# A change to a kernel

A Trainium2 kernel in raw Bass. Each change is traced through the code before it is run; then its result is given, and at the end why.

## The inputs

The reference program's inputs, by name, type and shape:

~~~text
x: float32 [3125, 256]
src: int32 [50000]
dst: int32 [50000]
edge_weight: float32 [50000]
L0_gnn_fc_w: float32 [3, 256, 256]
L0_gnn_fc_b: float32 [3, 256]
L0_gnn_ch_w: float32 [3, 4, 64, 64]
L0_gnn_ch_b: float32 [3, 4, 64]
L0_gnn_mlp_w: float32 [256, 768]
L0_gnn_mlp_b: float32 [256]
L1_gnn_theta_w: float32 [256, 256]
L1_gnn_theta_b: float32 [256]
L1_gnn_phi_w: float32 [256, 256]
L1_gnn_phi_b: float32 [256]
L2_gnn_W: float32 [256, 256]
L2_gnn_a_left: float32 [8, 32]
L2_gnn_a_right: float32 [8, 32]
L3_gnn_thetas: float32 [3, 256, 256]
L3_gnn_phis: float32 [3, 256, 256]
L3_gnn_gammas: float32 [3, 256]
L3_gnn_betas: float32 [3, 256]
~~~

## The kernel

This version passes the check below. Parts that the changes do not touch are left out, as marked.

~~~python
import concourse.bass as bass
from concourse import mybir
from contextlib import ExitStack, contextmanager
F32 = mybir.dt.float32
BF16 = mybir.dt.bfloat16
F16 = mybir.dt.float16
I32 = mybir.dt.int32
ALU = mybir.AluOpType
ACT = mybir.ActivationFunctionType
AX = mybir.AxisListType
ds = bass.ds
P = 128
N = 3125
E = 50000
D = 256
NT = (N + P - 1) // P
NP = NT * P
LAST = N - (NT - 1) * P
GT = 4
NG = -(-E // (P * GT))
SETS = 6
DEEP = 2 * SETS
ET = NG * GT
# ... lines 24 to 27 left out
LOW = -1e38
HEADS = 8
TW = D + HEADS
RW = D + 2 * HEADS
OB = 4
BT = 2 * GT
NB = ET // BT
LO = 32
HI = -(-(N + 1) // LO)
LAYERS = 3
NODE_UNROLL = 5
EPS = 1e-5
OOB = 60000.0
class Count:
    def __init__(self, eng, sem):
        self.eng, self.sem, self.n, self.turn, self.per, self.at = eng, sem, 0, 0, 0, 0
    def inc(self, ins):
        self.n += 1
        ins.then_inc(self.sem, 1)
        return ins
# ... lines 48 to 51 left out
    def link(self, ins):
        self.inc(ins)
        self.wait()
# ... lines 55 to 62 left out
def pipelined(total, unroll, eng, *steps, flat=False, head=0):
    most = max(lead for _, lead in steps)
    turns = 0 if flat else (total - head - max(most, 3)) // unroll
    def straight(s):
        for fn, lead in steps:
            if 0 <= s + lead < total:
                fn(s + lead, (s + lead) % unroll, (s + lead) // unroll)
    for s in range(-most, head):
        straight(s)
    if turns:
        with eng.Fori(0, turns) as i:
            for j in range(unroll):
                for fn, lead in steps:
                    fn(i * unroll + (head + j + lead), (j + lead) % unroll, i + (head + j + lead) // unroll)
    for s in range(head + turns * unroll, total):
        straight(s)
class Gathered:
    def __init__(self, sem):
        self.sem, self.before = sem, 0
# ... lines 82 to 96 left out
        before, Stage.used = Stage.used, sorted(s.num for s in self.sems)
# ... lines 98 to 109 left out
def build(nc, a, out):
    top = ExitStack()
    Stage.used = []
    with top:
        gathered = [Gathered(top.enter_context(nc.semaphore(f"gathered_{k}"))) for k in range(DEEP)]
        tails = [Gathered(top.enter_context(nc.semaphore(f"tail_{k}"))) for k in range(GT)]
        def sb(name, shape, dt=F32):
            return top.enter_context(nc.sbuf_tensor(name, shape, dt))
        def dram(name, shape, dt=F32):
            return nc.dram_tensor(name, shape, dt).ap()
        def carve(base, *wanted):
            at, made = 0, []
# ... lines 122 to 136 left out
        X = sb("X", [P, NT, D])
        ARENA = sb("ARENA", [P, NT * 3 * RW])
        AGW_BASE = ARENA[:, 0:NT * RW]
        AGW = AGW_BASE.rearrange("p (t d) -> p t d", d=RW)
        AGG = AGW[:, :, 0:D]
# ... lines 142 to 147 left out
        G, = carve(GBASE, ((SETS * GT, TW), F32))
# ... lines 149 to 164 left out
        NST, LOWE = sb("NST", [P, ET]), sb("LOWE", [P, ET])
# ... lines 166 to 171 left out
        before = sb("before", [P, P])
        upto = sb("upto", [P, P])
        iota_b = sb("iota_b", [P, P], BF16)
        iota_h = sb("iota_h", [P, ET], F16)
        GW = sb("GW", [P, LAYERS, 2, D])
        GB = sb("GB", [P, LAYERS, D])
        TURNED = sb("TURNED", [P, (3 * LAYERS + 3) * 2 * D])
        MW, TH1, DF1, W2, TH3, DF3 = carve(TURNED, ((LAYERS, 2, D), F32), *[((2, D), F32)] * 3, *[((LAYERS, 2, D), F32)] * 2)
        WA = sb("WA", [P, 2, 2 * HEADS])
        CHB, MB = sb("CHB", [P, LAYERS, D]), sb("MB", [P, D])
        B1 = sb("B1", [P, D])
        GAMT, BETT = sb("GAMT", [P, 2 * LAYERS]), sb("BETT", [P, 2 * LAYERS])
        DSTF, WE = sb("DSTF", [P, ET]), sb("WE", [P, ET])
        SRCI, BYSRC = sb("SRCI", [P, ET], I32), sb("BYSRC", [P, ET], I32)
        pos = BYSRC[:, :].bitcast(F32)
        dkey_hi = pos
        norm_out, norm_in = sb("norm_out", [P, NT]), sb("norm_in", [P, NT])
# ... lines 189 to 193 left out
        T = dram("table", [NP, D])
# ... lines 195 to 200 left out
        PRC, PAC = (rows[0:EP, :].rearrange("(p c) d -> p c d", c=CHAIN) for rows in (PR, PA))
        count_src, start_src = sb("count_src", [HI, LO]), sb("start_src", [HI, LO])
        count_dst, start_dst, small = (v[0:HI] for v in carve(ROWSUMS, ((LO,), F32), ((LO,), F32), ((LO + 2,), F32)))
        pick, rows_of = sb("pick", [HI, NT]), sb("rows_of", [HI, 4])
        START, CNT, HAS, LASTE, T1, T2_, T3 = range(7)
        CHUNKS = [slice(k, k + NODE_UNROLL) for k in range(0, NT - NODE_UNROLL, NODE_UNROLL)] + [slice(NT - NODE_UNROLL, NT - 1), slice(NT - 1, NT)]
        def one_hot(eng, dst, key, t, n, width):
            return eng.tensor_tensor(dst, key[:, ds(t, n)].unsqueeze(2).broadcast_to([P, n, width]),
                                     iota_b[:, 0:width].unsqueeze(1).broadcast_to([P, n, width]), ALU.is_equal)
        def one_hot_pairs(eng, dst, key, t, n, width, iota2):
            shape = [P, n // 2, width, 2]
            return eng.tensor_tensor(dst, key[:, ds(t, n)].rearrange("p (a b) -> p a b", b=2).unsqueeze(2).broadcast_to(shape),
                                     iota2[:, 0:width, :].unsqueeze(1).broadcast_to(shape), ALU.is_equal)
# ... lines 214 to 216 left out
        def setup():
            whole, part = E // CHAIN, E % CHAIN
            zero, misc, iota2, dst_i, brow_f = carve(
                TURNED, ((4 * ET,), F32), ((2 * RW + 2,), F32), ((HI, 2), BF16), ((ET,), I32), ((P + 1,), F32))
            sent, low_sent = misc[0:1, 0:RW], misc[0:1, RW:RW + D]
            prev_i, prev_f = misc[:, 2 * RW:2 * RW + 1].bitcast(I32), misc[:, 2 * RW + 1:2 * RW + 2]
            pads = slice(P - 32, P)
            key_tmp, iota_i, fc, ch, fcb, fcb_wide, hot, added, XT, TMP, spread, iota_pi = carve(
                WORK, ((2, ET), I32), ((ET,), I32), ((LAYERS * 2, D), F32), ((LAYERS * 2, D), F32), ((LAYERS * 2,), F32),
                ((LAYERS * 2, P), F32), ((2 * HB * (HI + LO),), BF16), ((HB, LO), F32), ((NODE_UNROLL, D), F32),
                ((NODE_UNROLL, D), F32), ((P,), F32), ((1,), I32))
# ... lines 228 to 234 stand in the diff
                         "hot", "made", "held", "summed", "wide", "gw_made", "gw_moved", "chain",
                         "spread", "picked", "rooted", "masks", "xturned", "xt", "product", "scaled", "done", "stored", "row_stored")
                (zeroed, filled, prev_in, padded, blank, src_in, dst_in, w_in, gcn_in, x_in, rest_in, cast_dst,
                 hot_sem, made, held, summed, wide, gw_made, gw_moved, chain,
                 spread_sem, picked, rooted, masks, xturned, xt, product, scaled, done, stored, row_stored) = (st.sem(n) for n in names)
                cols = st.stack.enter_context(nc.psum_tensor("set_cols", [P, 3, 512], F32))
                wide_ps = st.stack.enter_context(nc.psum_tensor("set_wide", [P, 4, 512], F32))
                picked_ps = st.stack.enter_context(nc.psum_tensor("set_pick", [P, 512], F32))
                block = st.block()
                @block.gpsimd
                def _(eng):
                    eng.memset(ident[:, :], 0.0).then_inc(zeroed, 1)
                    eng.memset(ones[:, :], 1.0).then_inc(zeroed, 1)
                    eng.iota(iota_i[:, :], pattern=[[1, ET]], base=0, channel_multiplier=0).then_inc(zeroed, 1)
                    eng.iota(iota_pi, pattern=[[0, 1]], base=0, channel_multiplier=1).then_inc(zeroed, 1)
                    eng.memset(ch, 0.0).then_inc(blank, 1)
                    eng.memset(X[:, NT - 1, :], 0.0).then_inc(blank, 1)
# ... lines 252 to 258 left out
                    eng.memset(spread[0:HI, 0:4 * NT], 0.0).then_inc(zeroed, 1)
                    eng.wait_ge(zeroed, 5)
                    eng.affine_select(out=spread[0:HI, 0:4 * NT], in_=spread[0:HI, 0:4 * NT], compare_op=ALU.not_equal, fill=1.0,
# ... lines 262 to 264 left out
                    eng.memset(low_sent, LOW).then_inc(zeroed, 1)
                    eng.wait_ge(zeroed, 8)
                    eng.memset(sent[0:1, D + HEADS:RW], LOW).then_inc(zeroed, 1)
                    eng.memset(added[0:HI], 0.0).then_inc(summed, 1)
                    with eng.Fori(0, steps) as i:
# ... lines 270 to 273 left out
                def _(eng):
                    def edges(columns, flat, sem):
                        eng.dma_start(columns[0:whole, :], flat[0:whole * CHAIN].rearrange("(p t) -> p t", t=CHAIN)).then_inc(sem, 16)
                        eng.dma_start(columns[whole:whole + 1, 0:part], flat[whole * CHAIN:E].rearrange("(o t) -> o t", o=1)).then_inc(sem, 16)
                    eng.wait_ge(padded, 4)
                    edges(SRCI, a["src"], src_in)
                    edges(dst_i, a["dst"], dst_in)
                    edges(WE, a["edge_weight"], w_in)
                    with nc.allow_non_contiguous_dma("the edge in front of each chain, and a bias across the partitions"):
                        ends = a["dst"][0:whole * CHAIN].rearrange("(p t) -> p t", t=CHAIN)[:, CHAIN - 1:CHAIN]
# ... lines 284 to 298 stand in the diff
                               a["L0_gnn_ch_b"].rearrange("(o l) c d -> o (l c d)", o=1), LAYERS * D)
                    spread_row(MB[:, :], a["L0_gnn_mlp_b"].rearrange("(o d) -> o d", o=1), D)
                    spread_row(B1[:, :], a["L1_gnn_theta_b"].rearrange("(o d) -> o d", o=1), D)
                    with nc.allow_non_contiguous_dma("factors and shifts by feature down the partitions"):
                        eng.dma_start(GAMT[:, :], a["L3_gnn_gammas"].rearrange("l (k p) -> p (l k)", p=P)).then_inc(rest_in, 16)
                        eng.dma_start(BETT[:, :], a["L3_gnn_betas"].rearrange("l (k p) -> p (l k)", p=P)).then_inc(rest_in, 16)
                    eng.wait_ge(zeroed, 9)
                    eng.dma_start(flag_src.rearrange("(p c) o -> p (c o)", p=P), zero[:, 0:ET]).then_inc(row_stored, 16)
                    for h in range(2):
                        eng.dma_start(ERE.rearrange("(p c) h -> p (c h)", p=P)[:, h * 4 * ET:(h + 1) * 4 * ET], zero).then_inc(row_stored, 16)
# ... lines 309 to 322 stand in the diff
                    def count(first, turns):
                        with eng.Fori(0, turns) as i:
                            for b in range(2):
                                n = i * 2 + (first + b)
                                eng.wait_ge(held, n + 1)
                                eng.wait_ge(hot_sem, n * 2 + 2)
                                for k in range(HB):
# ... lines 330 to 339 stand in the diff
                            for k in range(2):
                                last = eng.matmul(wide_ps[:, 2, m * D:m * D + D], fc[:, 2 * l + k, m * P:m * P + P],
                                                  ch[:, 2 * l + k, :], start=k == 0, stop=k == 1)
                        last.then_inc(gw_made, 1)
                        if l:
                            eng.wait_ge(gw_moved, 2 * l)
                        for k in range(2):
# ... lines 347 to 355 stand in the diff
                            eng.wait_ge(filled, 1)
                        if t >= 3:
                            eng.wait_ge(xt, t - 2)
                        for k in range(2):
# ... lines 360 to 369 stand in the diff
                            last = eng.matmul(wide_ps[:, t % 4, 0:D], XT[:, slot, k * P:(k + 1) * P], GW[:, 0, k, :],
# ... lines 371 to 376 stand in the diff
                    eng.memset(SRCI[pads, part:ET], N).then_inc(padded, 1)
                    eng.memset(dst_i[pads, part:ET], N).then_inc(padded, 1)
                    eng.memset(WE[pads, part:ET], 0.0).then_inc(padded, 1)
                    eng.memset(prev_i, -1).then_inc(padded, 1)
                    eng.wait_ge(zeroed, 4)
                    c.inc(eng.tensor_copy(iota_p[:, :], iota_pi))
# ... lines 383 to 385 left out
                    eng.wait_ge(padded, 4)
# ... lines 387 to 390 left out
                        c.link(eng.tensor_copy(lo[:, :], key_tmp[:, 1]))
                    split(SRCI[:, :], key_hi, key_lo)
                    def hots(first, turns):
                        with eng.Fori(0, turns) as i:
                            for b in range(2):
                                n = i * 2 + (first + b)
# ... lines 397 to 407 stand in the diff
                    c.link(eng.tensor_reduce(rows_of[:, :], grid.rearrange("p t q -> p q t"), AX.X, ALU.add))
                    eng.wait_ge(summed, steps + 1)
                    c.link(eng.tensor_reduce(count_src[:, :], added[0:HI].rearrange("p t l -> p l t"), AX.X, ALU.add))
                    c.link(spread_counts(c, count_src, spread[0:HI, :].rearrange("p (q l) -> p q l", q=4)))
                    eng.sem_inc(spread_sem, 1)
# ... lines 413 to 424 stand in the diff
                    def finish(t, slot, _):
                        eng.wait_ge(scaled, t + 1)
                        eng.scalar_tensor_tensor(AGG[:, t, :], GB[:, 0, :], norm_out[:, t:t + 1], TMP[:, slot, :],
                                                 ALU.mult, ALU.add).then_inc(done, 1)
                    pipelined(NT, u, eng, (finish, 0), flat=True)
# ... lines 430 to 432 left out
                    c.link(eng.tensor_copy(brow_f, iota_i[:, 0:P + 1]))
                    c.link(eng.tensor_scalar(BROW[:, :], brow_f, float(CHAIN), float(CHAIN), ALU.mult, ALU.add))
                    c.inc(eng.tensor_scalar(key_tmp[:, 1], dst_i, LO - 1, None, ALU.bitwise_and))
                    c.link(eng.tensor_scalar(key_tmp[:, 0], dst_i, LO.bit_length() - 1, None, ALU.arith_shift_right))
                    c.inc(eng.tensor_copy(dkey_hi[:, :], key_tmp[:, 0]))
# ... lines 438 to 446 stand in the diff
                            for b in range(2):
                                n = i * 2 + (first + b)
# ... lines 449 to 468 stand in the diff
                            eng.wait_ge(rooted, 3)
# ... lines 470 to 476 stand in the diff
            c.link(c.eng.tensor_copy(chain, tmp_i))
            c.link(c.eng.scalar_tensor_tensor(place, chain, -float(CHAIN), edge, ALU.mult, ALU.add))
            c.link(c.eng.tensor_scalar(tmp, place, float(CHAIN), None, ALU.is_ge))
            c.link(c.eng.tensor_tensor(chain, chain, tmp, ALU.add))
            c.link(c.eng.scalar_tensor_tensor(place, tmp, -float(CHAIN), place, ALU.mult, ALU.add))
# ... lines 482 to 484 left out
        def node_numbers(c, w):
# ... lines 486 to 505 left out
            c.link(c.eng.tensor_scalar(ALONE[:, w, :], f[:, T1, :], -1.0, -LOW, ALU.add, ALU.mult))
# ... lines 507 to 510 left out
        def numbers_and_weights_beside(st, name):
            names = ("dhot", "dmade", "raw_in", "ph3_in", "ready", "wmade", "wmoved", "chain", "summed", "above", "spread",
                     "picked", "rooted", "over", "reached")
            (dhot, dmade, raw_in, ph3_in, ready, wmade, wmoved, chain, summed, above, spread_sem,
             picked, rooted, over, reached) = (st.sem(f"side_{n}") for n in names)
            hd = st.stack.enter_context(nc.psum_tensor(f"{name}_hd", [P, 512], F32))
            wp = st.stack.enter_context(nc.psum_tensor(f"{name}_wp", [P, 512], F32))
            dhi, dlo, spread, mlp, th1, ph1, w2, B1b, AV, th3 = carve(
                AGW_BASE, ((2, DB, HI), BF16), ((2, DB, LO), BF16), ((2, P), F32), ((2, LAYERS * D), F32),
                ((2, D), F32), ((2, D), F32), ((2, D), F32), ((D,), F32), ((2, D), F32), ((2 * LAYERS, D), F32))
            ph3 = mlp.rearrange("p m (l i) -> p (m l) i", l=LAYERS)
# ... lines 522 to 527 left out
            steps = NT // u
            def chain_step(g):
                return next(((n, w, g - g0) for n, (g0, w) in enumerate(((38, 1), (groups + 7, 0))) if 0 <= g - g0 <= steps + 2), None)
            groups = ET // DB
            TURN = 8
            turns = [(lambda m, k, l=l: mlp[:, m, l * D + k * P:l * D + k * P + P], MW[:, l]) for l in range(LAYERS)]
# ... lines 534 to 536 left out
            turns += [(lambda m, k, l=l: th3[:, 2 * l + m, k * P:k * P + P], TH3[:, l]) for l in range(LAYERS)]
# ... lines 538 to 541 left out
            def on_sync(eng):
                def loads(g, q, turn):
# ... lines 544 to 554 left out
                    if g == TURN + 8:
                        eng.wait_ge(wmoved, LAYERS)
                        eng.dma_start(ph3, a["L3_gnn_phis"].rearrange("l (m p) i -> p (l m) i", p=P)).then_inc(ph3_in, 16)
                return [], [(loads, 0)]
            def on_vector(eng):
# ... lines 560 to 564 left out
                def spread_both(n, count, start):
# ... lines 566 to 570 left out
                    eng.sem_inc(spread_sem, 1)
                def numbers(n, w):
                    eng.wait_ge(picked, n)
                    c.link(eng.tensor_copy(node_f[:, START:CNT + 1, :], wp[:, 0:2 * NT].rearrange("p (k t) -> p k t", k=2)))
                    node_numbers(c, w)
                def chains(n, w, i):
                    done = n * (steps + 1)
                    if i < steps:
                        if i == 0:
                            eng.wait_ge(wmoved, len(turns))
                        if done + i:
                            eng.wait_ge(over, done + i)
# ... lines 583 to 587 left out
                    if i == steps:
                        eng.wait_ge(over, done + steps)
# ... lines 590 to 600 left out
                    if i == steps + 2:
                        eng.wait_ge(over, done + steps + 1)
# ... lines 603 to 605 left out
                def extras(g, q, turn):
# ... lines 607 to 643 left out
                    if g == groups + 6:
                        numbers(2, 0)
                        eng.sem_inc(rooted, 1)
                    if g == groups + 8:
                        eng.wait_ge(rooted, 2)
# ... lines 649 to 655 left out
            def on_tensor(eng):
                def extras(g, q, turn):
# ... lines 658 to 667 left out
                    if g in (35, groups + 4):
                        eng.wait_ge(spread_sem, 1 if g == 35 else 2)
                        for k in range(2):
                            last = eng.matmul(wp[:, k * NT:(k + 1) * NT], spread[0:HI, k, :], pick[:, :], start=True, stop=True)
                        last.then_inc(picked, 1)
                    if chain_step(g) is not None:
                        n, w, i = chain_step(g)
                        done = n * (steps + 1)
                        if i < steps:
                            eng.wait_ge(reached, done + i + 1)
                            for j in range(u):
                                t = i * u + j
                                rows = slice(0, P if t < NT - 1 else HI * LO - (NT - 1) * P)
                                last = eng.matmul(kp[:, 0:2 * (P + 1)], onesb[rows, :], overs[rows, j, :], start=t == 0, stop=t == NT - 1)
                            last.then_inc(over, 1)
                        if i == steps + 1:
                            eng.wait_ge(reached, done + steps + 1)
# ... lines 685 to 687 left out
                    if j is not None:
                        nat = turns[j][0]
                        eng.wait_ge(raw_in, 8 * 16)
                        eng.wait_ge(ready, 2 if j >= len(turns) - LAYERS else 1)
# ... lines 692 to 698 left out
            def on_scalar(eng):
                def extras(g, q, turn):
                    j = turn_of(g - 1)
                    if j is not None:
                        eng.wait_ge(wmade, j + 1)
                        eng.activation(turns[j][1], wp[:, :].rearrange("p (k d) -> p k d", k=2), ACT.Copy).then_inc(wmoved, 1)
                    if g == groups + 7:
                        eng.wait_ge(rooted, 1)
                        eng.activation(norm_in[:, :], norm_in[:, :], ACT.Sqrt).then_inc(rooted, 1)
                return [], [(extras, 0)]
            return dict(flat=True, vector=on_vector, tensor=on_tensor, scalar=on_scalar, sync=on_sync)
        RANKS = ET // RB // 2
        def rank_beside(layer):
            first = (layer - 1) * RANKS
            steps = RANKS
            def beside(st, name):
# ... lines 715 to 720 left out
                def at(phase, fn):
# ... lines 722 to 725 left out
                def on_vector(eng):
# ... lines 727 to 731 left out
                    def places(k, b):
                        eng.wait_ge(met, k + 3)
                        for n in range(RB):
                            eng.scalar_tensor_tensor(rank_tmp[:, n, :], pb[:, n * P:(n + 1) * P], 2.0, upto[:, :],
                                                     ALU.is_equal, ALU.mult, accum_out=rank[:, 0, n:n + 1]).then_inc(passed, 1)
# ... lines 737 to 739 left out
                        eng.tensor_reduce(rank[:, 1, :], sel[:, :, :], AX.X, ALU.add).then_inc(passed, 1)
# ... lines 741 to 763 left out
                def on_scalar(eng):
                    eng.sem_inc(taken, 1)
                    def take(k, b):
                        eng.wait_ge(flipped, k + 1)
                        eng.wait_ge(met, k + 1)
                        eng.activation(rank_t[0:HI, b, 0, :], turned_hot[0:HI, 0, :], ACT.Copy)
                        eng.activation(rank_t[0:LO, b, 1, :], turned_hot[0:LO, 1, :], ACT.Copy)
                        eng.activation(rank_tf[0:HI, b, :], turned_hot[0:HI, 0, :], ACT.Copy).then_inc(taken, 1)
# ... lines 772 to 841 left out
        def node_products(name, stage, w1, out1, w2=None, out2=None, gather=None, table=None, table2=None, scatter=None, marks=None,
# ... lines 843 to 845 left out
            with Stage(nc, name) as st:
                names = ("staged", "turned", "xt", "made", "moved", "done", "chain", "passed", "stored", "selected", "crossed", "mended",
                         "ends_turned", "carried")
                staged, turned, xt, made, moved, done, chain, passed, stored, selected, crossed, mended, ends_turned, carried = (st.sem(n) for n in names)
                got = gathered[0:NT // u]
                if norm is not None:
                    added, aggregated, rooted, factors, apart = (
                        st.sem(n) for n in ("added", "aggregated", "rooted", "factors", "apart"))
# ... lines 854 to 859 left out
                if gather is not None or scatter is not None or marks is not None:
                    @block.gpsimd
                    def _(eng):
                        if gather is not None:
                            rows, index = gather
# ... lines 865 to 870 left out
                        if scatter is not None:
                            source, rows, index = scatter
                            for t in range(NT):
                                eng.wait_ge(done, u + t + 1)
# ... lines 875 to 879 left out
                def _(eng):
                    eng.sem_inc(done, u)
                    def select(t, slot, _):
                        eng.wait_ge(crossed, t + 1)
                        eng.tensor_scalar(SEL[:, slot, :], iota_b[:, :], KJ[:, crossing, ds(t, 1)], None, ALU.is_equal).then_inc(selected, 1)
# ... lines 885 to 890 left out
                    def add_up(t, slot, turn):
# ... lines 892 to 904 left out
                        eng.bn_stats(BS[:, slot, :], tile_of(X, t)).then_inc(added, 1)
# ... lines 906 to 911 left out
                    def apply(t, slot, _):
                        eng.wait_ge(rooted, t + 1)
# ... lines 914 to 919 left out
                    def ahead(t, slot, turn):
                        if gather is not None:
                            got[slot].arrived(eng, turn + 1)
                            eng.wait_ge(crossed, t + (u + 1))
                            eng.tensor_tensor(tile_of(AGG, t), xps[:, t % 2, 0:D], tile_of(AGG, t), ALU.add).then_inc(mended, 1)
# ... lines 925 to 938 left out
                def _(eng):
# ... lines 940 to 961 left out
                    def product(t, slot, _):
                        eng.wait_ge(xt, t + (u + 1))
                        eng.wait_ge(done, t + 2)
# ... lines 965 to 976 left out
                def _(eng):
                    eng.sem_inc(xt, u)
                    if crossing:
                        eng.wait_ge(ends_turned, 2)
                        eng.activation(CARRY, mps[:, 1, 0:D], ACT.Copy).then_inc(carried, 1)
                    def ahead(t, slot, _):
                        eng.wait_ge(turned, t + (u + 1))
                        eng.wait_ge(made_free, t + 1)
                        eng.activation(C[:, t, 0:D] if keep_turned else XT[:, slot, :], tps[:, t % 2, 0:D], ACT.Copy).then_inc(xt, 1)
                    def behind(t, slot, _):
                        eng.wait_ge(made, t + 1)
                        eng.wait_ge(done, t + 1)
                        eng.sem_inc(passed, 1)
                        out1(eng, t, slot, mps[:, t % 4, 0:D]).then_inc(done if out2 is None else moved, 1)
                    made_free = done
                    def square_root(t, slot, _):
                        eng.wait_ge(aggregated, t * 2 + 2)
                        eng.activation(root[:, slot:slot + 1], root[:, slot:slot + 1], ACT.Sqrt).then_inc(rooted, 1)
                    def keep(t, slot, _):
                        eng.wait_ge(factors, t * 2 + 2)
                        eng.activation(tile_of(X, t), tile_of(X, t), ACT.Identity,
                                       bias=shift[:, slot:slot + 1], scale=factor[:, slot:slot + 1]).then_inc(staged, 1)
# ... lines 999 to 1003 left out
                if tables:
                    @block.sync
                    def _(eng):
                        for at in CHUNKS:
                            eng.wait_ge(done, u + at.stop)
                            for src, dst in tables:
                                eng.dma_start(dst[at.start * P:at.stop * P, :].rearrange("(t p) d -> p t d", p=P),
                                              src[:, at, :]).then_inc(stored, 16)
                        eng.wait_ge(stored, len(CHUNKS) * 16 * len(tables))
# ... lines 1013 to 1026 left out
        def gcn_table(layer):
            def out1(eng, t, slot, ps):
                return eng.activation(TMP[:, slot, :], ps, ACT.Copy, scale=norm_out[:, ds(t, 1)])
            def out2(eng, t, slot, ps, done):
                eng.tensor_tensor(tile_of(X, t), ps[:, D:2 * D], tile_of(X, t), ALU.add)
                eng.scalar_tensor_tensor(tile_of(AGG, t), GB[:, layer, :], norm_out[:, ds(t, 1)], TMP[:, slot, :],
                                         ALU.mult, ALU.add).then_inc(done, 1)
# ... lines 1034 to 1036 left out
        def edge_pass(name, index, ops, mask, weighted, beside=nothing_beside, picks=()):
# ... lines 1038 to 1041 left out
            def slot(g, k):
                at = g % sets * GT + k
# ... lines 1044 to 1046 left out
            CH, BITS = 5, NT // 5
# ... lines 1048 to 1050 left out
            with Stage(nc, name) as st:
                got = gathered[0:sets]
                stored = [st.sem(f"stored{b}") for b in range(OB // 2)]
# ... lines 1054 to 1056 left out
                if picks:
                    keyed, laid, spread, hots, used = (st.sem(n) for n in ("keyed", "laid", "spread", "hots", "used"))
# ... lines 1059 to 1061 left out
                flat = side.get("flat", True)
# ... lines 1063 to 1066 left out
                def _(eng):
                    def store(g, q, turn):
                        if g == NG - 2:
                            eng.wait_ge(linked, g * GT + (GT + 8))
                            eng.dma_start(PRC[:, g * GT:(g + 1) * GT, :], O[:, g % OB, :, :]).then_inc(stored[g % OB // 2], 16)
                        elif g == NG - 1:
                            for k in range(GT):
                                eng.wait_ge(linked, g * GT + (k + 9))
                                eng.dma_start(PRC[:, g * GT + k:g * GT + k + 1, :], O[:, g % OB, k:k + 1, :]).then_inc(stored[g % OB // 2], 16)
# ... lines 1076 to 1097 left out
                def _(eng):
# ... lines 1099 to 1104 left out
                    def pick(g, q, turn):
# ... lines 1106 to 1120 left out
                    steps = [*early, *([(pick, 0)] if picks else []), *late]
# ... lines 1122 to 1126 left out
                def _(eng):
                    def move(g, q, turn):
                        if g < NG - 1:
                            got[g % sets].arrived(eng, dmas(g))
                        for h in range(2):
                            eng.wait_ge(linked, g * GT + (2 * h + 2))
                            bank = mv[:, 2 * (q % 2) + h, :]
                            for k in range(2):
                                if g == NG - 1:
                                    tails[2 * h + k].arrived(eng, 1)
                                last = eng.activation(bank[:, k * D:(k + 1) * D], slot(g, 2 * h + k), ACT.Copy,
                                                      scale=WE[:, ds(g * GT + (2 * h + k), 1)])
                            last.then_inc(moved, 1)
                    early, late = beside_on("scalar", eng)
                    steps = [*early, *([(move, 0)] if weighted else []), *late]
# ... lines 1142 to 1144 left out
                def _(eng):
                    eng.sem_inc(linked, 8)
                    def link(g, q, turn):
                        for k in range(GT):
                            if k == 0 and g >= OB and g % 2 == 0:
                                eng.wait_ge(stored[g % OB // 2], g // OB * 16)
                            if not weighted:
                                if g == NG - 1:
                                    tails[k].arrived(eng, 1)
                                elif k == 0:
                                    got[g % sets].arrived(eng, dmas(g))
                                here = slot(g, k)
                                if k == GT - 1 and g in pick_of:
                                    eng.wait_ge(used, (pick_of[g] + 1) * BITS)
                                    here = made_ps[:, pick_of[g] % 4, 0:D]
                            else:
                                if k % 2 == 0:
                                    eng.wait_ge(moved, g * 2 + (k // 2 + 1))
                                here = mv[:, 2 * (q % 2) + k // 2, k % 2 * D:(k % 2 + 1) * D]
                            if k == 0 and isinstance(g, int) and g == 0:
                                eng.tensor_copy(O[:, 0, 0, :], here).then_inc(linked, 1)
                                continue
                            eng.wait_ge(linked, g * GT + (k + 8))
                            behind = O[:, q % OB, k - 1, :] if k else O[:, (q - 1) % OB, GT - 1, :]
                            eng.scalar_tensor_tensor(O[:, q % OB, k, :], behind, mask[:, ds(g * GT + k, 1)], here, op0, op1).then_inc(linked, 1)
# ... lines 1170 to 1175 left out
                    def one_hots(g, q, turn):
                        if g in pick_of:
                            i = pick_of[g]
                            eng.wait_ge(spread, i + 1)
                            for c in range(BITS):
                                if i >= 2:
                                    eng.wait_ge(used, (i - 2) * BITS + c + 1)
                                at = slice(c * CH, (c + 1) * CH)
# ... lines 1184 to 1200 left out
        def batch_norm(name, layer, gather, w1=None, table=None, out_rows=None):
            u = NODE_UNROLL
            SELS, CARRY, HALVES = carve(GBASE, ((u, P), F32), ((D,), F32), ((2, P), F32))
            with Stage(nc, name) as st:
# ... lines 1205 to 1213 left out
                def _(eng):
                    rows, index = gather
# ... lines 1216 to 1220 left out
                def _(eng):
# ... lines 1222 to 1230 left out
                    def turn(t):
# ... lines 1232 to 1235 left out
                        for k in range(2):
                            at = slice(k * P, (k + 1) * P)
# ... lines 1238 to 1257 left out
                def _(eng):
# ... lines 1259 to 1270 left out
                    if w1 is None:
                        for c in range(NT // u):
                            at = slice(c * u, (c + 1) * u)
# ... lines 1274 to 1279 left out
                def _(eng):
# ... lines 1281 to 1320 left out
                    def rows_of(k):
# ... lines 1322 to 1331 left out
                        at = slice(k * u, (k + 1) * u)
                        c.link(eng.tensor_scalar(RST[:, at], MV[:, at, 1], EPS, None, ALU.add))
                        eng.sem_inc(spread, 1)
                    def factors_of(k):
                        at = slice(k * u, (k + 1) * u)
# ... lines 1337 to 1346 left out
                def _(eng):
                    for k in range(NT // u):
# ... lines 1349 to 1354 left out
                        rows = slice(k * u, min((k + 1) * u, NT - 1))
# ... lines 1356 to 1362 left out
        def all_beside(*parts):
            def beside(st, name):
                sides = [part(st, name) for part in parts]
                def steps_on(engine):
                    def steps(eng):
# ... lines 1368 to 1419 left out
        def attention_pass():
# ... lines 1421 to 1430 left out
            with Stage(nc, "att") as st:
                got = gathered[0:SETS]
                stored = [st.sem(f"stored{b}") for b in range(OB)]
# ... lines 1434 to 1466 left out
                def _(eng):
                    def pack(b, q, turn):
# ... lines 1469 to 1478 left out
                        rows = G[:, 2 * q % SETS * GT:2 * q % SETS * GT + BT, D:TW]
# ... lines 1480 to 1497 left out
                def _(eng):
# ... lines 1499 to 1542 left out
                    def gather_up(b, q, turn):
# ... lines 1544 to 1557 left out
                        for h in range(2):
                            if h == 0 and not at_start:
                                eng.wait_ge(linked, b * BT)
                            for k in range(2):
                                s = (2 * q + h) % SETS * GT + 2 * k
                                rows = G[:, s:s + 2, 0:D].rearrange("p t (h c) -> p t h c", h=HEADS)
# ... lines 1564 to 1594 left out
        def attention_nodes(w1, table):
            u = NODE_UNROLL
            ONE = 4 * u
            with Stage(nc, "comb") as st:
# ... lines 1599 to 1715 left out
                def _(eng):
# ... lines 1717 to 1737 left out
                    def scores(k):
                        T = chunk(k)
# ... lines 1740 to 1750 left out
                    def shares(k):
                        T = chunk(k)
# ... lines 1753 to 1763 left out
                    def join(k):
                        T = chunk(k)
# ... lines 1766 to 1777 left out
                    def factors_of(k):
                        T = chunk(k)
# ... lines 1780 to 1859 left out
~~~

## The check

Each version is built for the chip and then run in the instruction-level simulator with its race detector on. The run must end, and the outputs must be finite and agree with the reference within bounds. A version can fail by a data race, a semaphore race, a deadlock, NaN or inf, wrong values, a read of memory that it has not written, or a refusal by the build. The simulator fills memory that was never written with NaN and refuses most reads of bytes that still belong to an earlier tile.

## Change 1, to the kernel above

~~~diff
--- before.py
+++ after.py
@@ -228,7 +228,7 @@
             oh_hi = hot[:, 0:2 * HB * HI].rearrange("p (s a w b) -> p s a w b", s=2, b=2, w=HI)
             oh_lo = hot[:, 2 * HB * HI:2 * HB * (HI + LO)].rearrange("p (s a w b) -> p s a w b", s=2, b=2, w=LO)
             steps = ET // HB
-            half = steps // 2
+            MOST = 10
             u = NODE_UNROLL
             with Stage(nc, "set") as st:
                 names = ("zeroed", "filled", "prev_in", "padded", "blank", "src_in", "dst_in", "w_in", "gcn_in", "x_in", "rest_in", "cast_dst",
@@ -284,15 +284,15 @@
                         eng.dma_start(prev_i[1:P, :], ends).then_inc(prev_in, 16)
                         eng.wait_ge(blank, 2)
                         eng.dma_start(fcb, a["L0_gnn_fc_b"].rearrange("l (k p) -> p (l k)", p=P)).then_inc(gcn_in, 16)
+                    for k in range(NT // u):
+                        rows = slice(k * u, min((k + 1) * u, NT - 1))
+                        eng.dma_start(X[:, rows, :], a["x"][rows.start * P:rows.stop * P, :].rearrange("(t p) d -> p t d", p=P)).then_inc(x_in, 16)
+                    eng.dma_start(X[0:LAST, NT - 1, :], a["x"][(NT - 1) * P:N, :]).then_inc(x_in, 16)
                     eng.dma_start(fc, a["L0_gnn_fc_w"].rearrange("l (k p) i -> p (l k) i", p=P)).then_inc(gcn_in, 16)
                     for c in range(4):
                         for l in range(LAYERS):
                             eng.dma_start(ch[64 * (c % 2):64 * (c % 2) + 64, 2 * l + c // 2, 64 * c:64 * c + 64],
                                           a["L0_gnn_ch_w"][l, c]).then_inc(gcn_in, 16)
-                    for k in range(NT // u):
-                        rows = slice(k * u, min((k + 1) * u, NT - 1))
-                        eng.dma_start(X[:, rows, :], a["x"][rows.start * P:rows.stop * P, :].rearrange("(t p) d -> p t d", p=P)).then_inc(x_in, 16)
-                    eng.dma_start(X[0:LAST, NT - 1, :], a["x"][(NT - 1) * P:N, :]).then_inc(x_in, 16)
                     def spread_row(dst, src, width):
                         eng.dma_start(dst, src.broadcast_to([P, width])).then_inc(rest_in, 16)
                     spread_row(CHB[:, :, :].rearrange("p l d -> p (l d)"),
@@ -309,14 +309,14 @@
                     eng.dma_start(PR[ROW_ZERO:ROW_ZERO + 1, :], zero[0:1, 0:D]).then_inc(row_stored, 16)
                     eng.dma_start(PR[ROW_LOW:ROW_LOW + 1, :], low_sent).then_inc(row_stored, 16)
                     eng.dma_start(PA[ROW_ZERO:ROW_ZERO + 1, :], sent).then_inc(row_stored, 16)
-                    for k in range(NT // u):
-                        eng.wait_ge(done, (k + 1) * u)
-                        eng.dma_start(T[k * u * P:(k + 1) * u * P, :].rearrange("(t p) d -> p t d", p=P),
-                                      AGG[:, k * u:(k + 1) * u, :]).then_inc(stored, 16)
+                    for at in CHUNKS:
+                        eng.wait_ge(done, at.stop)
+                        eng.dma_start(T[at.start * P:at.stop * P, :].rearrange("(t p) d -> p t d", p=P),
+                                      AGG[:, at, :]).then_inc(stored, 16)
                     eng.wait_ge(rest_in, 80)
                     eng.wait_ge(w_in, 32)
                     eng.wait_ge(row_stored, 96)
-                    eng.wait_ge(stored, NT // u * 16)
+                    eng.wait_ge(stored, len(CHUNKS) * 16)
                 @block.tensor
                 def _(eng):
                     eng.sem_inc(made, 2)
@@ -330,10 +330,7 @@
                                     last = eng.matmul(wide_ps[0:HI, b, k * LO:(k + 1) * LO], oh_hi[:, b, k // 2, :, k % 2],
                                                       oh_lo[:, b, k // 2, :, k % 2], start=True, stop=True)
                                 last.then_inc(made, 1)
-                    count(0, half // 2)
-                    eng.wait_ge(gcn_in, 14 * 16)
-                    eng.wait_ge(wide, 2 * LAYERS)
-                    for l in range(LAYERS):
+                    def layer_weights(l):
                         if l:
                             eng.wait_ge(gw_moved, 2 * l - 1)
                         for m in range(2):
@@ -347,9 +344,14 @@
                             last = eng.matmul(wide_ps[:, 3, 0:D], fcb_wide[:, 2 * l + k, :], ch[:, 2 * l + k, :],
                                               start=k == 0, stop=k == 1)
                         last.then_inc(gw_made, 1)
-                    count(half // 2 * 2, (steps - half // 2 * 2) // 2)
-                    eng.wait_ge(spread_sem, 1)
-                    eng.matmul(picked_ps[:, 0:NT], spread[0:HI, :], pick[:, :], start=True, stop=True).then_inc(picked, 1)
+                    count(0, MOST)
+                    eng.wait_ge(gcn_in, 14 * 16)
+                    eng.wait_ge(wide, 2 * LAYERS)
+                    layer_weights(0)
+                    count(2 * MOST, steps // 2 - MOST)
+                    def pick_counts():
+                        eng.wait_ge(spread_sem, 1)
+                        eng.matmul(picked_ps[:, 0:NT], spread[0:HI, :], pick[:, :], start=True, stop=True).then_inc(picked, 1)
                     def turn(t, slot, _):
                         if t == 0:
                             eng.wait_ge(x_in, 16 * (NT // u + 1))
@@ -360,10 +362,12 @@
                             last = eng.transpose(cols[:, t % 3, k * P:(k + 1) * P], X[:, t, k * P:(k + 1) * P], ident[:, :])
                         last.then_inc(xturned, 1)
                     def multiply(t, slot, _):
+                        if t == 4:
+                            pick_counts()
                         eng.wait_ge(xt, t + 1)
                         if t < 4:
                             eng.wait_ge(held, steps + 2)
-                            eng.wait_ge(gw_moved, 2 * LAYERS)
+                            eng.wait_ge(gw_moved, 2)
                         else:
                             eng.wait_ge(scaled, t - 3)
                         for k in range(2):
@@ -371,6 +375,9 @@
                                               start=k == 0, stop=k == 1)
                         last.then_inc(product, 1)
                     pipelined(NT, u, eng, (turn, 2), (multiply, 0), flat=True)
+                    eng.wait_ge(scaled, NT)
+                    for l in range(1, LAYERS):
+                        layer_weights(l)
                 @block.vector
                 def _(eng):
                     c = Count(eng, chain)
@@ -397,11 +404,17 @@
                                 eng.wait_ge(made, n + 1)
                                 one_hot_pairs(eng, oh_hi[:, b], key_hi, n * HB, HB, HI, iota2).then_inc(hot_sem, 1)
                                 one_hot_pairs(eng, oh_lo[:, b], key_lo, n * HB, HB, LO, iota2).then_inc(hot_sem, 1)
-                    hots(0, half // 2)
+                    hots(0, MOST)
                     eng.wait_ge(gcn_in, 14 * 16)
                     for q in range(2 * LAYERS):
                         eng.tensor_scalar(fcb_wide[:, q, :], ones[:, :], fcb[:, q:q + 1], None, ALU.mult).then_inc(wide, 1)
-                    hots(half // 2 * 2, (steps - half // 2 * 2) // 2)
+                    hots(2 * MOST, steps // 2 - MOST)
+                    eng.wait_ge(cast_dst, 1)
+                    eng.wait_ge(prev_in, 16)
+                    c.link(eng.tensor_copy(prev_f, prev_i))
+                    c.inc(eng.tensor_tensor(NST[:, 1:ET], DSTF[:, 1:ET], DSTF[:, 0:ET - 1], ALU.is_equal))
+                    c.link(eng.tensor_tensor(NST[:, 0:1], DSTF[:, 0:1], prev_f, ALU.is_equal))
+                    c.link(eng.tensor_scalar(LOWE[:, :], NST[:, :], -1.0, -LOW, ALU.add, ALU.mult))
                     eng.wait_ge(filled, 4)
                     grid = spread[0:HI, 0:4 * NT].rearrange("p (t q) -> p t q", q=4)
                     c.inc(eng.tensor_reduce(pick[:, :], grid, AX.X, ALU.add))
@@ -413,12 +426,6 @@
                     eng.wait_ge(picked, 1)
                     c.link(eng.tensor_scalar(norm_out[:, :], picked_ps[:, 0:NT], 1.0, None, ALU.max))
                     eng.sem_inc(rooted, 1)
-                    eng.wait_ge(cast_dst, 1)
-                    eng.wait_ge(prev_in, 16)
-                    c.link(eng.tensor_copy(prev_f, prev_i))
-                    c.inc(eng.tensor_tensor(NST[:, 1:ET], DSTF[:, 1:ET], DSTF[:, 0:ET - 1], ALU.is_equal))
-                    c.link(eng.tensor_tensor(NST[:, 0:1], DSTF[:, 0:1], prev_f, ALU.is_equal))
-                    c.link(eng.tensor_scalar(LOWE[:, :], NST[:, :], -1.0, -LOW, ALU.add, ALU.mult))
                     eng.wait_ge(rooted, 2)
                     c.link(eng.reciprocal(norm_out[:, :], norm_out[:, :]))
                     eng.sem_inc(rooted, 1)
@@ -438,9 +445,6 @@
                     c.link(eng.tensor_copy(dkey_lo[:, :], key_tmp[:, 1]))
                 @block.scalar
                 def _(eng):
-                    eng.wait_ge(dst_in, 32)
-                    eng.wait_ge(padded, 4)
-                    eng.activation(DSTF[:, :], dst_i, ACT.Copy).then_inc(cast_dst, 1)
                     eng.sem_inc(held, 2)
                     def hold(first, turns):
                         with eng.Fori(0, turns) as i:
@@ -449,20 +453,26 @@
                                 eng.wait_ge(made, n + 3)
                                 eng.activation(HIST[0:HI, ds(n * HB, HB), :],
                                                wide_ps[0:HI, b, 0:HB * LO].rearrange("p (k l) -> p k l", l=LO), ACT.Copy).then_inc(held, 1)
-                    hold(0, half // 2)
-                    for l in range(LAYERS):
+                    def move_weights(l):
                         eng.wait_ge(gw_made, 2 * l + 1)
                         eng.activation(GW[:, l], wide_ps[:, 2, :].rearrange("p (k d) -> p k d", k=2), ACT.Copy).then_inc(gw_moved, 1)
                         eng.wait_ge(gw_made, 2 * l + 2)
                         eng.activation(GB[:, l, :], wide_ps[:, 3, 0:D], ACT.Copy).then_inc(gw_moved, 1)
-                    hold(half // 2 * 2, (steps - half // 2 * 2) // 2)
-                    eng.wait_ge(rooted, 1)
-                    eng.activation(norm_out[:, :], norm_out[:, :], ACT.Sqrt).then_inc(rooted, 1)
+                    hold(0, MOST)
+                    move_weights(0)
+                    eng.wait_ge(dst_in, 32)
+                    eng.wait_ge(padded, 4)
+                    eng.activation(DSTF[:, :], dst_i, ACT.Copy).then_inc(cast_dst, 1)
+                    hold(2 * MOST, steps // 2 - MOST)
                     def take(t, slot, _):
                         eng.wait_ge(xturned, t + 1)
                         if t >= u:
                             eng.wait_ge(product, t - u + 1)
                         eng.activation(XT[:, slot, :], cols[:, t % 3, 0:D], ACT.Copy).then_inc(xt, 1)
+                    for t in range(4):
+                        take(t, t, 0)
+                    eng.wait_ge(rooted, 1)
+                    eng.activation(norm_out[:, :], norm_out[:, :], ACT.Sqrt).then_inc(rooted, 1)
                     def scale(t, slot, _):
                         eng.wait_ge(product, t + 1)
                         if t == 0:
@@ -470,7 +480,12 @@
                         if t >= u:
                             eng.wait_ge(done, t - u + 1)
                         eng.activation(TMP[:, slot, :], wide_ps[:, t % 4, 0:D], ACT.Copy, scale=norm_out[:, t:t + 1]).then_inc(scaled, 1)
-                    pipelined(NT, u, eng, (take, 1), (scale, 0), flat=True)
+                    for t in range(NT):
+                        scale(t, t % u, t // u)
+                        if t + 4 < NT:
+                            take(t + 4, (t + 4) % u, (t + 4) // u)
+                    for l in range(1, LAYERS):
+                        move_weights(l)
         def whole_chains(c, edge, chain, place, tmp, tmp_i):
             c.link(c.eng.tensor_scalar(chain, edge, 1.0 / CHAIN, None, ALU.mult))
             c.link(c.eng.tensor_copy(tmp_i, chain))
~~~

### Trace

1. The hunks in order. (a) `half` goes and `MOST = 10` comes. (b) Sync: the X loads (`x_in`) move ahead of the fc and ch loads (`gcn_in`). (c) Sync: the T stores go by `CHUNKS`, touching `done` and `stored`. (d) Tensor: the layer loop becomes `layer_weights(l)`, run for 0 after 20 counts and for 1 and 2 at the very end, on wide_ps banks 2 and 3; the pick matmul becomes `pick_counts`. (e) Tensor: `multiply` calls it at t == 4, and the `gw_moved` wait drops from 6 to 2. (f) Vector: the hots split changes, and the NST/LOWE block moves before the pick reduction. (g) Scalar: the DSTF cast moves after `move_weights(0)`, four takes go ahead of the sqrt, then scale(t) and take(t+4) alternate, with layers 1 and 2 last.

2. Step counts. NT = 25, NG = 98, ET = 392, HI = 98. HB is in a left-out line. The old halves cover every step only if `steps` is even, and `HB * LO` must fit 512 columns; HB = 14 gives 28. Then `count(0, MOST)` covers n = 0..19 and `count(2 * MOST, steps // 2 - MOST)` covers 20..27. Another even count, such as 98, gives 20 + 78. Tensor, vector and scalar use the same pair of ranges. No printed line uses `half` afterwards.

3. Sync loads. Do the X loads still follow the memset of X's last tile? `eng.wait_ge(blank, 2)` stands before them on the same queue, and it covers both `ch` and `X[:, NT - 1, :]`. gcn_in still gets 1 + 1 + 12 = 14 increments of 16; x_in gets 5 + 1, and `turn(0)` waits for 16*6. The counts agree.

4. T stores. CHUNKS is 0:5, 5:10, 10:15, 15:20, 20:24, 24:25. The waits on done are 5, 10, 15, 20, 24, 25, and finish(t) brings done to t+1. Six stores give 96, and the wait is `len(CHUNKS) * 16` = 96. Every row of T is written once.

5. Counting around the interruption. Tensor count 20 waits held >= 21 (19 holds on top of the initial 2) and hot_sem >= 42. Before it, `layer_weights(0)` needs gcn_in and wide = 6, which vector gives after hots 19. Hots 19 needs made >= 20, meaning 18 counts. Can vector stall? Hots 20 and 21 need made 21 and 22, which counts 0..19 give; hots 22 needs count 20, which follows layer_weights(0). Scalar hold 19 needs made 22 and then `move_weights(0)` needs gw_made 1 and 2, both from layer_weights(0), whose l = 0 body has no gw_moved wait. Scalar then waits dst_in and padded, which depend on none of these, casts, and holds 20. Count 22 needs held 23, meaning hold 20. No circle here.

6. Vector's moved block. `eng.wait_ge(cast_dst, 1)` comes after hots 27, while the cast comes on scalar before hold 20. Could vector wait for a cast that waits for vector? Besides dst_in and padded, the cast needs only layer_weights(0), already fed by `wide`. DSTF, prev_i and prev_f have the same waits as before, and `c.link` separates each dependent pair. Later reads of dst_i on vector still follow the cast_dst wait. NST and LOWE read nothing that the pick reduction writes.

7. First trips of the node loop. Tensor runs turn 0, turn 1, then turn 2/multiply 0, turn 3/multiply 1, turn 4/multiply 2, turn 5/multiply 3, turn 6/multiply 4. Turn 3 needs xt 1, turn 6 needs xt 4. Multiply 0..3 need held = steps + 2 and gw_moved 2, both from scalar work placed before the takes. Scalar takes 0..3 need xturned 1..4; turn 3 sits behind multiply 0, which needs only xt 1. So all four takes finish before scalar blocks on rooted 1.

8. Is `pick_counts` at t = 4 late enough to lock? It needs spread_sem from vector, which waits on summed and its own chain. Picked then lets vector write norm_out and raise rooted to 1; scalar takes the square root (2), vector the reciprocal (3), scale(0) runs on product 1, take(4) needs xturned 5 (turn 4, already issued), and multiply 4 goes on with xt 5 and scaled 1. Nothing earlier on tensor needs rooted.

9. Middle and last trips. At t = 10 scalar runs scale(10): product 11, done 6. Then take(14): xturned 15 and product 10. Turn 14 is issued at s = 12, behind multiply 11, which needs xt 12 (take 11, after scale 7) and scaled 8. Turn 14 itself needs xt 12. All are earlier on scalar. For the last, take(24) follows scale(20) and multiply(24) needs scaled 21; scale 21..24 follow with no take.
Slots: take(t) overwrites XT slot t%5 after product t-4, so multiply(t-5) has read it; turn(t) overwrites cols bank t%3 after take(t-3); scale overwrites TMP slot t%5 after done t-4.

10. Banks 2 and 3. Multiply 2 and 3 write where layer 0's weights lay; gw_moved 2 means both activations have read them. Banks 0 and 1 are covered by held. For t >= 4, `eng.wait_ge(scaled, t - 3)` clears the bank. At the end `eng.wait_ge(scaled, NT)` precedes layer 1, so every multiply bank has been read. Layer 1 passes gw_moved 1 and 2 at once; layer 2 waits 3 before bank 2 and 4 before bank 3, the numbers `move_weights(1)` makes. Each m group closes before the next start, so clearing the bank's written-bits, which the Trainium skill's PSUM page gives as bank-wide, harms no open group.

11. Do fc, ch and fcb_wide survive until the end? They are separate pieces of the one `carve(WORK, ...)` list from XT, TMP, key_tmp and spread, and no printed line of this stage writes them again. GW and GB layer 0 are read by multiply after gw_moved 2 and by finish after scaled, which follows product; layers 1 and 2 have no printed reader in this stage.

12. The last access: the activation into `GB[:, 2, :]` raises gw_moved to 6 and no wait now takes that value. A later stage reads GB by layer. Whether the end of `st.block()` drains the engines is in left-out lines. The printed code waits explicitly for its last DMAs; whether it must for compute cannot be read here, so this remains open.

13. Weighing: semaphore counts, slots and banks agree on first, middle and last trips, and no cycle appears. The riskiest new access is layer 1's write to banks 2 and 3 after the node loop, closed by `eng.wait_ge(scaled, NT)` with the gw_moved waits. A residual doubt is the un-awaited final move at the stage's end, which would show as a race. The forecast is a pass.

Verdict before the run: it passes the check (chance of passing: 82 in 100).

### Result

The version passed the check. It also gave the right result on a Trainium2 chip.

## Why change 1 passed

A near version deadlocked:

~~~text
DeadlockException: Deadlock detected!
simulate(): machine quiescent with 7 timeline(s) still parked — deadlock:
  Core 0: DVE waits for PE, PE waits for ACT, ACT waits for DVE.
  The program has branches, so an instruction said to be still to come may never run.
  Core 0: DVE is stuck at I-617 (TensorScalarPtr, kernel.py:427): set_picked (Sem137) is 0 and must be >= 1. PE I-321 (Matmult, kernel.py:354) would add 1, but comes 1 instruction after I-320, where PE is stuck.
[cut]
~~~

From that version to this one:

~~~diff
--- before.py
+++ after.py
@@ -363,4 +363,6 @@
                         last.then_inc(xturned, 1)
                     def multiply(t, slot, _):
+                        if t == 4:
+                            pick_counts()
                         eng.wait_ge(xt, t + 1)
                         if t < 4:
@@ -368,6 +370,4 @@
                             eng.wait_ge(gw_moved, 2)
                         else:
-                            if t == 4:
-                                pick_counts()
                             eng.wait_ge(scaled, t - 3)
                         for k in range(2):
~~~

The tightest place is the circle that `pick_counts()` has to break. Scalar runs takes 0 to 3, then waits for `rooted` 1. Vector raises it only after `eng.wait_ge(picked, 1)`, and `picked` comes from the matmul in `pick_counts()`. Take 4 follows `scale(0)`, which waits for `rooted` 3, so `xt` cannot reach 5 before the pick matmul.

In this version `pick_counts()` stands at the top of `multiply(4)`, ahead of `eng.wait_ge(xt, t + 1)`. What tensor issues before it needs at most `xt` 4: `turn(6)` and `multiply(3)`. Four takes supply that.

The near version called it in the `else` branch, after the wait for `xt` 5. Its message shows that circle: DVE waits for `set_picked` 1, PE would add it with I-321 but is stuck at I-320, and ACT waits for DVE. The part naming PE's semaphore is cut, but the message has PE waiting for ACT, and the only wait that the near version newly puts ahead of the matmul is the one for `xt` 5, which ACT raises.

The deciding rule comes from the code and the message: on one queue, the instruction that frees another engine must precede any wait that can be met, directly or through a third engine, only after it has run.

The trace in hindsight. Step 8 decided it: it follows pick, `rooted`, `scale(0)`, `take(4)` and only then `xt` 5, and step 7 supplies the four takes. Step 8 did not quote that `pick_counts()` precedes the `xt` wait, the very line order that separates the two versions. Step 2 takes HB = 14 as one case and the "hots 27" of step 6 assumes it; the line of HB is left out. Step 12 left open whether the stage's end covers the last `gw_moved`; the simulator run and the correct chip result show no fault there for this program.

To carry over. When a producer is moved into a software-pipelined step, list every wait ahead of it on its own queue and check that each can be met without what it produces, down to the line order within the step.
